# A change to a kernel

A Trainium2 kernel in raw Bass. Each change is traced through the code before it is run; then its result is given, and at the end why.

## The inputs

From the reference program:

~~~python
kernel_name = 'mk_conv_preact_d1_conv_nchw384_946706'
_drawn_inputs = setup_inputs
def setup_inputs(seed: int = 0):
    np.random.seed(seed)
    _w = jnp.asarray
    def _rec_inputs():
        import jax
        import jax.numpy as jnp
        _gk = jax.random.key(seed)
        x = -4.65e-05 + 0.9999 * jax.random.normal(jax.random.fold_in(_gk, 1), (32, 384, 64, 64), jnp.float32)
        return x
    x = _rec_inputs()
    def _L0_conv_setup():
        import jax, jax.numpy as jnp
        from jax import lax
        import numpy as np
        H, W = (64, 64)
        K = 5
        SIGMA = 0.5
        CHAN_PER_POS = 8
        INIT_STRIDE = 16
        BATCH = 32
        def _num_offsets(h, w, s):
            ny = (h - s) // s * 2 + 1
            nx = (w - s) // s * 2 + 1
            return (ny, nx, ny * nx - 1)
        def _displace(x, off_int):
            _, _, _, h, w = x.shape
            def shift_one(xp, dxy):
                dx, dy = (dxy[0], dxy[1])
                ys = jnp.arange(h) - dy
                xs = jnp.arange(w) - dx
                ym = (ys >= 0) & (ys < h)
                xm = (xs >= 0) & (xs < w)
                ysc = jnp.clip(ys, 0, h - 1)
                xsc = jnp.clip(xs, 0, w - 1)
                out = xp[:, :, ysc][:, :, :, xsc]
                return out * (ym[:, None] & xm[None, :]).astype(xp.dtype)
            return jax.vmap(shift_one, in_axes=(1, 0), out_axes=1)(x, off_int)
        key = jax.random.key(seed)
        k1, k2 = jax.random.split(key)
        ny, nx, npos = _num_offsets(H, W, INIT_STRIDE)
        C = npos * CHAN_PER_POS
        x = jax.random.normal(k1, (BATCH, C, H, W), dtype=jnp.float32)
        offs = []
        for ih in range(-(ny // 2), ny // 2 + 1):
            for iw in range(-(nx // 2), nx // 2 + 1):
                if ih == 0 and iw == 0:
                    continue
                offs.append([iw * INIT_STRIDE, ih * INIT_STRIDE])
        offset = jnp.asarray(np.array(offs, dtype=np.float32))
        offset = offset + jax.random.uniform(k2, offset.shape, dtype=jnp.float32, minval=-0.4, maxval=0.4)
        return {'x': x, 'offset': offset}
    _L0_conv_all = _L0_conv_setup()
    _L0_conv_in = {k: v for k, v in _L0_conv_all.items() if k in ('offset', )}
    del _L0_conv_all
    return {
        "x": x,
        "L0_conv_offset": _L0_conv_in["offset"],
    }
def setup_inputs(seed=0):
    import zlib
    import numpy as np
    out = dict(_drawn_inputs(seed))
    spreads = {}
    factors = {}
    for name, (base, spread) in spreads.items():
        noise = np.random.default_rng([zlib.crc32(name.encode()), seed]).standard_normal(out[name].shape)
        drawn = base * np.exp(spread * noise) if base else spread * noise
        out[name] = jnp.asarray(drawn.astype(out[name].dtype))
    for name, factor in factors.items():
        out[name] = (out[name] * factor).astype(out[name].dtype)
    return out
~~~

## The kernel

This version passes the check below. Lines that stand in the diff are not repeated here, as marked.

~~~python
import concourse.bass as bass
from concourse import mybir
from contextlib import ExitStack
F32 = mybir.dt.float32
I32 = mybir.dt.int32
ALU = mybir.AluOpType
ACT = mybir.ActivationFunctionType
AX = mybir.AxisListType
BATCH, CH, HW = 32, 384, 64
P = 128
POSITIONS = 48
B = 2
LANES = 4
R = 4
BLOCKS = HW // R
SUPER = 24
NSUPER = CH // SUPER
Q = SUPER // LANES
POS = 3
QP = Q // POS
GROUPS = 2
QG = Q // GROUPS
ROW = R * HW
STEP = Q * ROW
HALF = QG * ROW
CHUNK = 2 * ROW
CHUNKS = QG
# ... lines 28 to 35 stand in the diff
EPS = 1e-5
ROUND = 12582912.0
FAR = 200.0
OUT = 1024.0
def displaced_conv(nc: bass.Bass, x: bass.AP, offset: bass.AP, out: bass.AP):
    def tiled(a):
        return a.rearrange("(m b) (s q a) (h r) w -> m b s (a h) q (r w)", b=B, s=NSUPER, q=Q, a=LANES, r=R)
    x_t, out_t = tiled(x), tiled(out)
    off_row = offset.rearrange("(o p) k -> o (p k)", o=1)
    with ExitStack() as ctx:
        def sb(name, shape, dt=F32):
            return ctx.enter_context(nc.sbuf_tensor(name, shape, dt))
        def sem(name):
            return ctx.enter_context(nc.semaphore(name))
# ... lines 50 to 65 stand in the diff
        ax = sb("ax", [P, POS, HW])
        lane_i = sb("lane_i", [P, 1], I32)
        lane = sb("lane", [P, 1])
        half_lane = sb("half_lane", [P, 1])
        low_a = sb("low_a", [P, 1])
        low = sb("low", [P, 1])
        image = sb("image", [P, 1])
        same = sb("same", [P, B])
        back = sb("back", [P, 1])
        column_i = sb("column_i", [P, P // B, B], I32)
        column = sb("column", [P, P // B, B])
        grid_i = sb("grid_i", [P, KINDS, HW], I32)
        grid = sb("grid", [P, KINDS, HW])
        src_i = sb("src_i", [P, KINDS], I32)
        src = sb("src", [P, KINDS])
        off = sb("off", [P, POSITIONS, 2])
        offc = sb("offc", [P, POSITIONS, 2])
        rnd_a = sb("rnd_a", [P, POSITIONS, 2])
        rnd = sb("rnd", [P, POSITIONS, 2])
        sub = sb("sub", [P, POSITIONS, 2])
        tap = sb("tap", [P, TAPS, POSITIONS * 2])
        tap_sq = sb("tap_sq", [P, TAPS, POSITIONS * 2])
        tap_e = sb("tap_e", [P, TAPS, POSITIONS * 2])
        tap_sum = sb("tap_sum", [P, POSITIONS, 2])
        tap_inv = sb("tap_inv", [P, POSITIONS, 2])
        shift5 = sb("shift5", [P, POSITIONS, KINDS])
        sub5 = sb("sub5", [P, POSITIONS, KINDS])
        gain = sb("gain", [P, POSITIONS])
        place5 = sb("place5", [P, POSITIONS, KINDS])
        ok_lo = sb("ok_lo", [P, POSITIONS, KINDS])
        ok_hi = sb("ok_hi", [P, POSITIONS, KINDS])
        valid5 = sb("valid5", [P, POSITIONS, KINDS])
        far5 = sb("far5", [P, POSITIONS, KINDS])
        place = sb("place", [P, POSITIONS, KINDS])
        t_int = sb("t_int", [P, POS, KINDS, HW])
        t_full = sb("t_full", [P, POS, KINDS, HW])
        t_isq = sb("t_isq", [P, POS, KINDS, HW])
        t_fsq = sb("t_fsq", [P, POS, KINDS, HW])
        t_exp = sb("t_exp", [P, POS, KINDS, HW])
        t_msk = sb("t_msk", [P, POS, KINDS, HW])
        next_ax = sb("next_ax", [P, POS, HW])
        yp = ctx.enter_context(nc.psum_tensor("yp", [P, LANES, 512], F32))
        xp = ctx.enter_context(nc.psum_tensor("xp", [P, 4, 2, ROW], F32))
        loaded = [sem(f"loaded{i}") for i in range(SLOTS)]
# ... lines 110 to 117 stand in the diff
        norm0_ready = sem("norm0_ready")
        norm1_ready = sem("norm1_ready")
        norm1_free = sem("norm1_free")
        y_done = sem("y_done")
# ... lines 122 to 128 stand in the diff
        prep = sem("prep")
        taps_sq = sem("taps_sq")
        taps_exp = sem("taps_exp")
        dist_ready = sem("dist_ready")
        sq_ready = sem("sq_ready")
        exp_ready = sem("exp_ready")
# ... lines 135 to 146 stand in the diff
            def superblock(c, head=False, tail=False):
                for s in range(STEPS):
                    step(c, s, head, tail)
            superblock(0, head=True)
            with nc_engine[0].Fori(1, NSUPER - 1) as c:
                superblock(c)
            superblock(NSUPER - 1, tail=True)
        nc_engine = [None]
        @block.sync
        def _(sync):
            sync.dma_start(off[:, :, :], off_row.to_broadcast([P, 2 * POSITIONS])).then_inc(off_loaded, 16)
            def load(c, s):
                for b in range(B):
                    sync.dma_start(xin[b:P:B, s], x_t[s, b, c]).then_inc(loaded[s], 16)
            for s in range(SLOTS):
                load(0, s)
            with sync.Fori(1, NSUPER) as c:
                for s in range(SLOTS):
                    sync.wait_ge(stored[s], 16 * B * c)
                    load(c, s)
            for s in range(SLOTS):
                sync.wait_ge(stored[s], 16 * B * NSUPER)
        @block.gpsimd
        def _(pool):
            nc_engine[0] = pool
            for a in range(LANES):
                rows = slice(32 * a, 32 * a + 32)
                pool.iota(grid_i[rows, 0:R, :], pattern=[[1, R], [-1, R], [-R, BLOCKS]], base=0,
                          channel_multiplier=R // B).then_inc(consts, 1)
                pool.iota(src_i[rows, 0:R], pattern=[[1, R]], base=0, channel_multiplier=R // B).then_inc(consts, 1)
                pool.iota(lane_i[rows], pattern=[[0, 1]], base=0, channel_multiplier=1).then_inc(consts, 1)
            pool.wait_ge(consts, 3 * LANES)
            pool.iota(column_i[:], pattern=[[0, P // B], [1, B]], base=0, channel_multiplier=0).then_inc(consts, 1)
            pool.wait_ge(consts, 3 * LANES + 1)
            for q in range(QP):
                rows = slice(64 * q, 64 * q + 64)
                pool.iota(grid_i[rows, R:KINDS, :], pattern=[[0, 1], [-1, HW]], base=0,
                          channel_multiplier=1).then_inc(consts, 1)
                pool.iota(src_i[rows, R:KINDS], pattern=[[0, 1]], base=0, channel_multiplier=1).then_inc(consts, 1)
            pool.wait_ge(consts, IOTAS)
            pool.memset(mhalf[:, :], -0.5).then_inc(filled, 1)
            def whole_distances(c):
                if c is 0:
                    pool.wait_ge(shifts, 1)
                else:
                    pool.wait_ge(made, c)
                pool.tensor_tensor(t_int[:], grid[:, None, :, :].to_broadcast([P, POS, KINDS, HW]),
                                   place[:, bass.ds(POS * c, POS), :].unsqueeze(3).to_broadcast([P, POS, KINDS, HW]),
                                   ALU.add).then_inc(dist_ready, 1)
            def full_distances(c):
                pool.wait_ge(dist_ready, 2 * c + 1)
                pool.tensor_tensor(t_full[:], t_int[:],
                                   sub5[:, bass.ds(POS * c, POS), :].unsqueeze(3).to_broadcast([P, POS, KINDS, HW]),
                                   ALU.add).then_inc(dist_ready, 1)
# ... lines 201 to 239 stand in the diff
                                   rstd[:, cv, col:col + 1], bias[:, cv, col:col + 1],
# ... lines 241 to 265 stand in the diff
            run(step)
        @block.vector
        def _(dve):
            nc_engine[0] = dve
            n = [0]
            def own(ins):
                n[0] += 1
                ins.then_inc(prep, 1)
            def settle():
                dve.wait_ge(prep, n[0])
            def tsc(o, i, s1, s2, op0, op1):
                own(nc.vector.tensor_scalar(o, i, s1, s2, op0, op1))
            def shift_and_fraction():
                dve.wait_ge(consts, IOTAS)
                own(nc.vector.tensor_copy(lane[:], lane_i[:]))
                own(nc.vector.tensor_copy(column[:], column_i[:]))
                own(nc.vector.tensor_copy(grid[:], grid_i[:]))
                own(nc.vector.tensor_copy(src[:], src_i[:]))
                settle()
                tsc(half_lane[:], lane[:], 0.5, -0.25, ALU.mult, ALU.add)
                settle()
                tsc(low_a[:], half_lane[:], ROUND, 0.0, ALU.add, ALU.add)
                settle()
                tsc(low[:], low_a[:], -ROUND, 0.0, ALU.add, ALU.add)
                settle()
                own(nc.vector.scalar_tensor_tensor(out=image[:], in0=low[:], scalar=-2.0, in1=lane[:],
                                                   op0=ALU.mult, op1=ALU.add))
                settle()
                own(nc.vector.tensor_copy(same[:, 1:2], image[:]))
                tsc(same[:, 0:1], image[:], -1.0, 1.0, ALU.mult, ALU.add)
                tsc(back[:], image[:], -float(R // B), 0.0, ALU.mult, ALU.add)
                settle()
                nc.vector.tensor_scalar(ones[:].rearrange("p (n b) -> p n b", b=B), column[:], image[:, 0:1],
                                        1.0 / (CHUNKS * P // B), ALU.is_equal, ALU.mult).then_inc(filled, 1)
                tsc(grid[:, 0:R], grid[:, 0:R], back[:, 0:1], 0.0, ALU.add, ALU.add)
                tsc(src[:, 0:R], src[:, 0:R], back[:, 0:1], 0.0, ALU.add, ALU.add)
                dve.wait_ge(off_loaded, 16)
                tsc(offc[:], off[:], FAR, -FAR, ALU.min, ALU.max)
                settle()
                tsc(rnd_a[:], offc[:], ROUND, 0.0, ALU.add, ALU.add)
                settle()
                tsc(rnd[:], rnd_a[:], -ROUND, 0.0, ALU.add, ALU.add)
                settle()
                own(nc.vector.tensor_tensor(sub[:], offc[:], rnd[:], ALU.subtract))
                for kind in range(KINDS):
                    own(nc.vector.tensor_copy(shift5[:, :, kind], rnd[:, :, 1 if kind < R else 0]))
                settle()
                for kind in range(KINDS):
                    own(nc.vector.tensor_copy(sub5[:, :, kind], sub[:, :, 1 if kind < R else 0]))
                for k in range(TAPS):
                    tsc(tap[:, k, :], sub[:].rearrange("p n k -> p (n k)"), float(k - TAPS // 2), 0.0, ALU.add, ALU.add)
                own(nc.vector.tensor_tensor(place5[:], shift5[:],
                                            src[:, None, :].to_broadcast([P, POSITIONS, KINDS]), ALU.add))
                settle()
                nc.vector.engine_nop().then_inc(taps_sq, 1)
                tsc(ok_lo[:], place5[:], 0.0, 0.0, ALU.is_ge, ALU.add)
                tsc(ok_hi[:], place5[:], float(HW - 1), 0.0, ALU.is_le, ALU.add)
                settle()
                own(nc.vector.tensor_tensor(valid5[:], ok_lo[:], ok_hi[:], ALU.mult))
                settle()
                tsc(far5[:], valid5[:], -OUT, OUT, ALU.mult, ALU.add)
                settle()
# ... lines 328 to 337 stand in the diff
                own(nc.vector.tensor_tensor(gain[:], tap_inv[:, :, 0], tap_inv[:, :, 1], ALU.mult))
                settle()
            def values(c):
                dve.wait_ge(exp_ready, c + 1)
                if c is not 0:
                    dve.wait_ge(next_ax_ready, c)
                    dve.wait_ge(next_ay_ready, B * c)
                nc.vector.scalar_tensor_tensor(out=t_msk[:].rearrange("p a k w -> p (a k w)"),
                                               in0=t_isq[:].rearrange("p a k w -> p (a k w)"), scalar=4.0,
                                               in1=t_exp[:].rearrange("p a k w -> p (a k w)"),
                                               op0=ALU.is_le, op1=ALU.mult).then_inc(made, 1)
            def swap_rows(c):
                if c is not 0:
# ... lines 351 to 413 stand in the diff
                if not start:
                    add_x(t - 1, s_old, 0)
                if more:
                    statistics(c_far, far, 2)
                if not start:
# ... lines 419 to 428 stand in the diff
                add_x(TOTAL - 1, STEPS - 1, part)
        @block.scalar
        def _(act):
            nc_engine[0] = act
            act.wait_ge(taps_sq, 1)
            nc.scalar.activation(tap_sq[:], tap[:], ACT.Square).then_inc(taps_sq, 1)
            act.wait_ge(taps_sq, 2)
            nc.scalar.activation(tap_e[:], tap_sq[:], ACT.Exp, scale=-2.0).then_inc(taps_exp, 1)
            def square(c, part):
                source, target = ((t_int, t_isq), (t_full, t_fsq))[part]
                act.wait_ge(dist_ready, 2 * c + part + 1)
                nc.scalar.activation(target[:], source[:], ACT.Square).then_inc(sq_ready, 1)
            def exponential(c):
                act.wait_ge(sq_ready, 2 * c + 2)
                nc.scalar.activation(t_exp[:], t_fsq[:], ACT.Exp, scale=-2.0).then_inc(exp_ready, 1)
            def fill_rows(c, part):
# ... lines 445 to 459 stand in the diff
                                     ACT.Identity, bias=bias[:, cv, col:col + 1],
                                     scale=rstd[:, cv, col:col + 1]).then_inc(norm0_ready, 1)
            def copy_y(t, v, first):
                act.wait_ge(y_done, t + 1)
                if not first:
                    act.wait_ge(x_done, ADDS * (t - 1))
                nc.scalar.activation(y[:, v].rearrange("p k r a m -> p a (k r) m"),
                                     yp[:, :, 0:POS * P].rearrange("p a (n m) -> p a n m", m=32),
                                     ACT.Copy).then_inc(y_ready, 1)
            square(0, 0)
            square(0, 1)
            exponential(0)
            act.wait_ge(filled, FILLS)
            for part in range(B):
# ... lines 474 to 497 stand in the diff
            run(step)
            for s in range(STEPS - BEHIND, STEPS):
# ... lines 500 to 577 stand in the diff
    import concourse.bacc as _bacc
    from concourse import mybir as _mybir
    from concourse.bass_utils import run_bass_kernel_spmd as _run
    nc = _bacc.Bacc("TRN2", target_bir_lowering=False, num_devices=1)
    arrays, args = {}, []
    for name in _INS:
        a = _np.ascontiguousarray(inputs[name])
        arrays[f"in_{name}_dram"] = a
        args.append(nc.dram_tensor(f"in_{name}_dram", a.shape, _mybir.dt.from_np(a.dtype), kind="ExternalInput").ap())
    args.append(nc.dram_tensor("out_dram", (BATCH, CH, HW, HW), F32, kind="ExternalOutput").ap())
    displaced_conv(nc, *args)
    r = _run(nc, [arrays], core_ids=[0])
    return r.results[0]["out_dram"]
~~~

## The check

Each version is built for the chip and then run in the instruction-level simulator with its race detector on. The run must end, and the outputs must be finite and agree with the reference within bounds. A version can fail by a data race, a semaphore race, a deadlock, NaN or inf, wrong values, a read of memory that it has not written, or a refusal by the build. The simulator fills memory that was never written with NaN and refuses most reads of bytes that still belong to an earlier tile. The race detector takes semaphore waits and drains, with what follows from them, as order. Queue order serves between TensorE's matmuls and transposes, except in the row-tile case below; on another engine it does not order a compute instruction's write after an earlier compute instruction's read, whatever the distance. It also counts as data races, when nothing orders them, two engines on one PSUM bank and 32-partition quadrant, reads included; two matmuls from different row tiles of one tiling mode into one bank and quadrant; and two Pool instructions in which different Q7 cores both read or both write the same 16 partitions, the cores being counted from each operand's start partition. A wait on an engine's compute instruction covers its earlier compute instructions. Most reads of SBUF or PSUM bytes last written under another tensor's name are refused, padding included.

## Change 1, to the kernel above

~~~diff
--- before.py
+++ after.py
@@ -28,8 +28,10 @@
 STEPS = BATCH // B
 TOTAL = NSUPER * STEPS
 SLOTS = 16
-QUAD = 4
-AHEAD = 10
+PAIR = 2
+LEAD = 2
+AHEAD = PAIR * (LEAD + 1)
+RING = 4
 BEHIND = 2
 KINDS = R + 1
 TAPS = 5
@@ -50,16 +52,17 @@
         xin = sb("xin", [P, SLOTS, Q, ROW])
         norm = sb("norm", [P, 2, R, Q * HW])
         y = sb("y", [P, 2, POS, R, LANES, 32])
-        stats = sb("stats", [P, 4, 2, CHUNKS, 3 * GROUPS])
-        both = sb("both", [P, 2, QUAD * GROUPS, 3])
-        mean_sq = sb("mean_sq", [P, 2, QUAD * GROUPS])
-        minus_mean = sb("minus_mean", [P, 2, QUAD * GROUPS])
-        inner = sb("inner", [P, 2, QUAD * GROUPS])
-        spread = sb("spread", [P, 2, QUAD * GROUPS])
-        var = sb("var", [P, 2, QUAD * GROUPS])
-        rstd = sb("rstd", [P, 2, QUAD * GROUPS])
-        bias = sb("bias", [P, 2, QUAD * GROUPS])
-        mhalf = sb("mhalf", [P, QUAD * GROUPS])
+        stats = sb("stats", [P, RING, PAIR, CHUNKS, 3 * GROUPS])
+        summands = sb("summands", [P, PAIR, CHUNKS, 3 * GROUPS])
+        both = sb("both", [P, 2, PAIR * GROUPS, 3])
+        mean_sq = sb("mean_sq", [P, 2, PAIR * GROUPS])
+        minus_mean = sb("minus_mean", [P, 2, PAIR * GROUPS])
+        inner = sb("inner", [P, 2, PAIR * GROUPS])
+        spread = sb("spread", [P, 2, PAIR * GROUPS])
+        var = sb("var", [P, 2, PAIR * GROUPS])
+        rstd = sb("rstd", [P, 2, PAIR * GROUPS])
+        bias = sb("bias", [P, 2, PAIR * GROUPS])
+        mhalf = sb("mhalf", [P, PAIR * GROUPS])
         ones = sb("ones", [P, P])
         next_ay = sb("next_ay", [P, POS, R, P])
         ay = sb("ay", [P, POS, R, P])
@@ -110,8 +113,12 @@
         stored = [sem(f"stored{i}") for i in range(SLOTS)]
         off_loaded = sem("off_loaded")
         bn_done = sem("bn_done")
-        stats_ready = sem("stats_ready")
+        summands_free = sem("summands_free")
+        copied = sem("copied")
+        first_summands = sem("first_summands")
+        summands_ready = sem("summands_ready")
         stat_summed = sem("stat_summed")
+        first_sums = sem("first_sums")
         sums_ready = sem("sums_ready")
         small = sem("small")
         coef_ready = sem("coef_ready")
@@ -122,7 +129,8 @@
         y_ready = sem("y_ready")
         x_started = sem("x_started")
         x_done = sem("x_done")
-        result_ready = sem("result_ready")
+        result0_ready = sem("result0_ready")
+        result1_ready = sem("result1_ready")
         consts = sem("consts")
         filled = sem("filled")
         shifts = sem("shifts")
@@ -135,12 +143,13 @@
         made = sem("made")
         next_ax_ready = sem("next_ax_ready")
         next_ay_ready = sem("next_ay_ready")
-        mats_ready = sem("mats_ready")
+        mats_ready = [sem(f"mats{k}_ready") for k in range(POS)]
         ax_ready = sem("ax_ready")
         block = ctx.enter_context(nc.Block())
         SMALLS = 6
         ADDS = 2
-        MATS = POS
+        PAIRS = TOTAL // PAIR
+        SPARE = 2
         IOTAS = 2 * LANES + 1 + LANES + 2 * 2
         FILLS = 2
         def run(step):
@@ -201,39 +210,51 @@
             def column_matrices(c):
                 pool.wait_ge(made, c + 1)
                 if c is not 0:
-                    pool.wait_ge(ax_ready, c)
+                    pool.wait_ge(ax_ready, STEPS * c)
                 pool.tensor_tensor(next_ax[:], t_msk[:, :, R, :],
                                    gain[:, bass.ds(POS * c, POS)].unsqueeze(2).to_broadcast([P, POS, HW]),
                                    ALU.mult).then_inc(next_ax_ready, 1)
-            def square_means(pair, j):
-                pool.wait_ge(bn_done, 2 * CHUNKS * (pair + 1))
-                means = stats[:, j].rearrange("p t n s -> p (t n) s")
-                pool.tensor_tensor(means[:, :, 0:6:3], means[:, :, 1:6:3], means[:, :, 1:6:3],
-                                   ALU.mult).then_inc(stats_ready, 1)
-            def coefficients(quad, v, used=True):
+            def make_summands(pair, j, early=False):
+                pool.wait_ge(bn_done, PAIR * CHUNKS * (pair + 1))
+                if pair is not 0:
+                    pool.wait_ge(stat_summed, pair)
+                pool.sem_inc(summands_free, 1)
+                source = stats[:, j].rearrange("p t n (g f) -> p (t n g) f", f=3)
+                target = summands[:].rearrange("p t n (g f) -> p (t n g) f", f=3)
+                pool.tensor_scalar(target[:, :, 1:3], source[:, :, 1:3], 1.0, 0.0, ALU.mult, ALU.add).then_inc(copied, 1)
+                pool.wait_ge(copied, pair + 1)
+                ready = pool.tensor_tensor(target[:, :, 0:1], source[:, :, 1:2], source[:, :, 1:2], ALU.mult)
+                if early:
+                    ready.then_inc(first_summands, 1)
+                else:
+                    ready.then_inc(summands_ready, PAIR)
+            def coefficients(pair, v, early=False, used=True):
                 mean = both[:, v, :, 1]
-                pool.wait_ge(sums_ready, 2 * (quad + 1))
+                if early:
+                    pool.wait_ge(first_sums, pair + 1)
+                else:
+                    pool.wait_ge(sums_ready, PAIR * (pair - 1))
                 if used:
-                    pool.wait_ge(norm0_ready, QUAD * (quad - 1))
-                    pool.wait_ge(norm1_ready, QUAD * (quad - 1))
+                    pool.wait_ge(norm0_ready, PAIR * (pair - 1))
+                    pool.wait_ge(norm1_ready, PAIR * (pair - 1))
                 pool.tensor_tensor(mean_sq[:, v], mean, mean, ALU.mult).then_inc(small, 1)
                 pool.tensor_scalar(minus_mean[:, v], mean, -1.0, 0.0, ALU.mult, ALU.add).then_inc(small, 1)
                 pool.tensor_scalar(inner[:, v], both[:, v, :, 2], 2.0 / CHUNK, EPS, ALU.mult,
                                    ALU.add).then_inc(small, 1)
-                pool.wait_ge(small, SMALLS * quad + 3)
+                pool.wait_ge(small, SMALLS * pair + 3)
                 pool.tensor_tensor(spread[:, v], inner[:, v], both[:, v, :, 0], ALU.add).then_inc(small, 1)
-                pool.wait_ge(small, SMALLS * quad + 4)
+                pool.wait_ge(small, SMALLS * pair + 4)
                 pool.tensor_tensor(var[:, v], spread[:, v], mean_sq[:, v], ALU.subtract).then_inc(small, 1)
-                pool.wait_ge(small, SMALLS * quad + 5)
+                pool.wait_ge(small, SMALLS * pair + 5)
                 pool.tensor_tensor(rstd[:, v], var[:, v], mhalf[:, :], ALU.pow).then_inc(small, 1)
-                pool.wait_ge(small, SMALLS * quad + 6)
+                pool.wait_ge(small, SMALLS * pair + 6)
                 pool.tensor_tensor(bias[:, v], minus_mean[:, v], rstd[:, v], ALU.mult).then_inc(coef_ready, 1)
-            def normalise(t, s, quad, first=False):
-                pool.wait_ge(coef_ready, quad + 1)
+            def normalise(t, s, pair, first=False):
+                pool.wait_ge(coef_ready, pair + 1)
                 if not first:
                     pool.wait_ge(y_done, t - 1)
                 pool.sem_inc(norm1_free, 1)
-                cv, col = s // QUAD % 2, GROUPS * (s % QUAD) + 1
+                cv, col = s // PAIR % 2, GROUPS * (s % PAIR) + 1
                 cols = slice(QG * HW, 2 * QG * HW)
                 pool.tensor_scalar(norm[:, s % 2, :, cols].rearrange("p r (q w) -> p q r w", w=HW),
                                    xin[:, s, QG:].rearrange("p q (r w) -> p q r w", w=HW),
@@ -241,25 +262,26 @@
                                    ALU.mult, ALU.add).then_inc(norm1_ready, 1)
             whole_distances(0)
             full_distances(0)
-            square_means(0, 0)
-            square_means(1, 1)
-            coefficients(0, 0, used=False)
+            make_summands(0, 0, early=True)
+            coefficients(0, 0, early=True, used=False)
+            normalise(0, 0, 0, first=True)
             column_matrices(0)
-            normalise(0, 0, 0, first=True)
-            square_means(2, 2)
-            square_means(3, 3)
+            make_summands(1, 1, early=True)
             def step(c, s, head, tail):
-                t, quad = STEPS * c + s, QUAD * c + s // QUAD
+                t, p = STEPS * c + s, STEPS // PAIR * c + s // PAIR
                 if not (tail and s == STEPS - 1):
-                    normalise(t + 1, (s + 1) % STEPS, QUAD * c + (s + 1) // QUAD, first=head and s == 0)
-                if s % 2 == 0 and not (tail and s // 2 + 4 >= STEPS // 2):
-                    square_means(STEPS // 2 * c + s // 2 + 4, s // 2 % 4)
-                if s % QUAD == 1 and not (tail and s // QUAD + 1 >= STEPS // QUAD):
-                    coefficients(quad + 1, (s // QUAD + 1) % 2, used=not (head and s < QUAD))
+                    normalise(t + 1, (s + 1) % STEPS, STEPS // PAIR * c + (s + 1) // PAIR, first=head and s == 0)
+                if head and s == 0:
+                    coefficients(1, 1, early=True, used=False)
+                if not (tail and s // PAIR + LEAD >= STEPS // PAIR):
+                    if s % PAIR == 0:
+                        make_summands(p + LEAD, (s // PAIR + LEAD) % RING)
+                    else:
+                        coefficients(p + LEAD, (s // PAIR + LEAD) % 2)
                 if not tail:
                     if s == 2:
                         whole_distances(c + 1)
-                    if s == 3:
+                    if s == 4:
                         full_distances(c + 1)
                     if s == 10:
                         column_matrices(c + 1)
@@ -328,10 +350,11 @@
                 own(nc.vector.tensor_tensor(place[:], shift5[:], far5[:], ALU.add))
                 settle()
                 nc.vector.engine_nop().then_inc(shifts, 1)
-            def all_gains():
+            def gain_sums():
                 dve.wait_ge(taps_exp, 1)
                 own(nc.vector.tensor_reduce(tap_sum[:].rearrange("p n k -> p (n k)"),
                                             tap_e[:].rearrange("p t m -> p m t"), AX.X, ALU.add))
+            def all_gains():
                 settle()
                 own(nc.vector.reciprocal(tap_inv[:], tap_sum[:]))
                 settle()
@@ -351,63 +374,70 @@
                     dve.wait_ge(y_done, STEPS * c)
                 dve.wait_ge(next_ay_ready, B * (c + 1))
                 for k in range(POS):
-                    nc.vector.tensor_copy(ay[:, k], next_ay[:, k]).then_inc(mats_ready, 1)
+                    nc.vector.tensor_copy(ay[:, k], next_ay[:, k]).then_inc(mats_ready[k], STEPS)
             def swap_columns(c):
                 dve.wait_ge(next_ax_ready, c + 1)
                 if c is not 0:
                     dve.wait_ge(x_done, ADDS * STEPS * c)
-                nc.vector.tensor_copy(ax[:], next_ax[:]).then_inc(ax_ready, 1)
+                nc.vector.tensor_copy(ax[:], next_ax[:]).then_inc(ax_ready, STEPS)
             def statistics(c, s, n, pair=None):
                 if n == 0:
                     dve.wait_ge(loaded[s], 16 * B * (c + 1))
                 if pair is not None:
-                    dve.wait_ge(stat_summed, pair - 3)
-                nc.vector.bn_stats(stats[:, s // 2 % 4, s % 2, n, :],
+                    if isinstance(pair, int) and pair < RING + LEAD:
+                        dve.wait_ge(first_summands, pair - RING + 1)
+                    else:
+                        dve.wait_ge(summands_ready, PAIR * (pair - RING + 1 - LEAD))
+                nc.vector.bn_stats(stats[:, s // PAIR % RING, s % PAIR, n, :],
                                    xin[:, s].rearrange("p (g q) f -> p q f g", g=GROUPS)[:, n]).then_inc(bn_done, 1)
-            def sums(pair, j, read=None):
-                n = 2 * GROUPS
-                if read is not None:
-                    dve.wait_ge(coef_ready, read)
+            def sums(pair, v, early=False, read=False):
+                if read:
+                    dve.wait_ge(coef_ready, pair - 1)
                 dve.wait_ge(stat_summed, pair + 1)
-                nc.vector.tensor_reduce(both[:, j // 2, n * (j % 2):n * (j % 2 + 1)].rearrange("p (t g) f -> p t (g f)", t=2),
-                                        xp[:, 3, 1, 0:n * 9].rearrange("p (t n e) -> p t e n", t=2, n=CHUNKS),
-                                        AX.X, ALU.add).then_inc(sums_ready, 1)
+                ready = nc.vector.tensor_reduce(
+                    both[:, v].rearrange("p (t g) f -> p t (g f)", t=PAIR),
+                    xp[:, 3, 1, 0:PAIR * GROUPS * 9].rearrange("p (t n e) -> p t e n", t=PAIR, n=CHUNKS), AX.X, ALU.add)
+                if early:
+                    ready.then_inc(first_sums, 1)
+                else:
+                    ready.then_inc(sums_ready, PAIR)
             def add_x(t, s, part):
                 dve.wait_ge(x_done, ADDS * t + part + 1)
                 if part == 0:
                     at = xin[:, s, 4:6, :]
-                    nc.vector.tensor_tensor(at, xp[:, 2:4, 0], at, ALU.add).then_inc(result_ready, 1)
+                    nc.vector.tensor_tensor(at, xp[:, 2:4, 0], at, ALU.add).then_inc(result0_ready, 1)
                 else:
                     at = xin[:, s, 0:4, :].rearrange("p (k h) f -> p h k f", h=QP)
-                    nc.vector.tensor_tensor(at, xp[:, 0:2], at, ALU.add).then_inc(result_ready, 1)
-            shift_and_fraction()
-            for s in range(QUAD):
+                    nc.vector.tensor_tensor(at, xp[:, 0:2], at, ALU.add).then_inc(result1_ready, 1)
+            def all_statistics(s):
                 for part in range(CHUNKS):
                     statistics(0, s, part)
-            sums(0, 0)
-            sums(1, 1)
+            shift_and_fraction()
+            nc.vector.engine_nop().then_inc(result0_ready, SPARE)
+            nc.vector.engine_nop().then_inc(result1_ready, SPARE)
+            all_statistics(0)
+            all_statistics(1)
+            gain_sums()
+            sums(0, 0, early=True)
             all_gains()
             values(0)
+            all_statistics(2)
             swap_columns(0)
             swap_rows(0)
-            for s in range(QUAD, 2 * QUAD):
-                for part in range(CHUNKS):
-                    statistics(0, s, part)
-            for s in range(2 * QUAD, AHEAD):
-                for part in range(CHUNKS):
-                    statistics(0, s, part, pair=4 if part == 0 and s == 2 * QUAD else None)
-            sums(2, 2)
-            sums(3, 3)
-            nc.vector.engine_nop().then_inc(result_ready, ADDS)
+            all_statistics(3)
+            sums(1, 1, early=True)
+            all_statistics(4)
+            all_statistics(5)
             def step(c, s, head, tail):
-                t, quad = STEPS * c + s, QUAD * c + s // QUAD
+                t, p = STEPS * c + s, STEPS // PAIR * c + s // PAIR
                 start = head and s == 0
                 far = (s + AHEAD) % STEPS
                 c_far = c + (s + AHEAD) // STEPS
                 more = not (tail and s + AHEAD >= STEPS)
                 s_old = (s - 1) % SLOTS
+                ring_used = far % PAIR == 0 and not (head and s + AHEAD < PAIR * RING)
                 if more:
-                    statistics(c_far, far, 0, STEPS // 2 * c + (s + AHEAD) // 2 if far % 2 == 0 else None)
+                    statistics(c_far, far, 0, p + LEAD + 1 if ring_used else None)
                     statistics(c_far, far, 1)
                 if s == STEPS - 1 and not tail:
                     swap_rows(c + 1)
@@ -419,10 +449,9 @@
                     add_x(t - 1, s_old, 1)
                 if s == 0 and not head:
                     swap_columns(c)
-                if s % 2 == 0 and not (tail and s // 2 + 4 >= STEPS // 2):
-                    sums(STEPS // 2 * c + s // 2 + 4, s // 2 % 4,
-                         read=quad + 1 if s % QUAD == 0 else None)
-                if not tail and s == 8:
+                if s % PAIR == 0 and not (tail and s // PAIR + LEAD >= STEPS // PAIR):
+                    sums(p + LEAD, (s // PAIR + LEAD) % 2, read=True)
+                if not tail and s == 9:
                     values(c + 1)
             run(step)
             for part in range(ADDS):
@@ -445,15 +474,15 @@
                 if part == 0:
                     act.wait_ge(made, c + 1)
                     if c is not 0:
-                        act.wait_ge(mats_ready, MATS * c)
+                        act.wait_ge(mats_ready[POS - 1], STEPS * c)
                 nc.scalar.activation(next_ay[:].rearrange("p n r (m b) -> p n (r m) b", b=B)[:, :, :, part],
                                      t_msk[:, :, 0:R].rearrange("p n r m -> p n (r m)"), ACT.Identity,
                                      scale=same[:, part:part + 1]).then_inc(next_ay_ready, 1)
-            def normalise(t, s, quad, first):
-                act.wait_ge(coef_ready, quad + 1)
+            def normalise(t, s, pair, first):
+                act.wait_ge(coef_ready, pair + 1)
                 if not first:
                     act.wait_ge(y_done, t - 1)
-                cv, col = s // QUAD % 2, GROUPS * (s % QUAD)
+                cv, col = s // PAIR % 2, GROUPS * (s % PAIR)
                 cols = slice(0, QG * HW)
                 nc.scalar.activation(norm[:, s % 2, :, cols].rearrange("p r (q w) -> p q r w", w=HW),
                                      xin[:, s, 0:QG].rearrange("p q (r w) -> p q r w", w=HW),
@@ -474,24 +503,25 @@
                 fill_rows(0, part)
             normalise(0, 0, 0, True)
             def store(c, s, t):
-                act.wait_ge(result_ready, ADDS * (t + 2))
+                act.wait_ge(result0_ready, SPARE + t + 1)
+                act.wait_ge(result1_ready, SPARE + t + 1)
                 for b in range(B):
                     act.dma_start(out_t[s, b, c], xin[b:P:B, s]).then_inc(stored[s], 16)
             def step(c, s, head, tail):
                 t = STEPS * c + s
-                nxt = (s + 1) % STEPS
-                q_next = QUAD * c + (s + 1) // QUAD
                 if not (tail and s == STEPS - 1):
-                    normalise(t + 1, nxt, q_next, head and s == 0)
+                    normalise(t + 1, (s + 1) % STEPS, STEPS // PAIR * c + (s + 1) // PAIR, head and s == 0)
                 copy_y(t, s % 2, head and s <= 1)
                 if s >= BEHIND:
                     store(c, s - BEHIND, t - BEHIND)
                 elif not head:
                     store(c - 1, s - BEHIND + STEPS, t - BEHIND)
                 if not tail:
-                    if 4 <= s < 6:
-                        square(c + 1, s - 4)
+                    if s == 4:
+                        square(c + 1, 0)
                     if s == 6:
+                        square(c + 1, 1)
+                    if s == 7:
                         exponential(c + 1)
                     if 10 <= s < 10 + B:
                         fill_rows(c + 1, s - 10)
@@ -500,78 +530,87 @@
                 store(NSUPER - 1, s, TOTAL - STEPS + s)
         @block.tensor
         def _(pe):
-            def sum_stats(pair, j, t=None):
-                pe.wait_ge(stats_ready, pair + 1)
-                if t is not None:
-                    pe.wait_ge(result_ready, ADDS * t + 1)
-                if pair is not 0:
-                    pe.wait_ge(sums_ready, pair)
-                nc.tensor.matmul(xp[:, 3, 1, 0:2 * GROUPS * 9], ones[:, :],
-                                 stats[:, bass.ds(j, 1)].rearrange("p v t g s -> p (v t g s)"),
+            def sum_stats():
+                nc.tensor.matmul(xp[:, 3, 1, 0:PAIR * GROUPS * 9], ones[:, :],
+                                 summands[:].rearrange("p t n s -> p (t n s)"),
                                  start=True, stop=True).then_inc(stat_summed, 1)
-            def y_products(t, v, first=False, c=None):
-                if not first:
-                    pe.wait_ge(y_ready, t)
-                for k in range(POS):
-                    if k < GROUPS:
-                        pe.wait_ge((norm0_ready, norm1_ready)[k], t + 1)
-                    if c is not None:
-                        pe.wait_ge(mats_ready, MATS * c + k + 1)
-                    for r in range(R):
-                        for m in range(2):
-                            cols, outs = slice(P * k + 64 * m, P * k + 64 * m + 64), slice(64 * m, 64 * m + 64)
-                            for a in range(LANES):
-                                rows = slice(32 * a, 32 * a + 32)
-                                last = nc.tensor.matmul(yp[outs, a, P * k:P * (k + 1)], norm[rows, v, r, cols],
-                                                        ay[rows, k, r, :], start=(r == 0), stop=(r == R - 1))
-                last.then_inc(y_done, 1)
-            def x_products(t, v, pair=None, column_set=None):
-                pe.wait_ge(result_ready, ADDS * t + 1)
-                if pair is not None:
-                    pe.wait_ge(sums_ready, pair + 1)
-                if column_set is not None:
-                    pe.wait_ge(ax_ready, column_set)
-                pe.wait_ge(y_ready, t + 1)
+            def y_product(k, v):
+                for r in range(R):
+                    for a in range(LANES):
+                        rows = slice(32 * a, 32 * a + 32)
+                        last = nc.tensor.matmul(yp[:, a, P * k:P * (k + 1)], norm[rows, v, r, P * k:P * (k + 1)],
+                                                ay[rows, k, r, :], start=(r == 0), stop=(r == R - 1))
+                if k == POS - 1:
+                    last.then_inc(y_done, 1)
+            def x_product(k, v):
+                for r in range(R):
+                    for h, m in ((0, 0), (1, 0), (0, 1), (1, 1)):
+                        rows, outs = slice(64 * h, 64 * h + 64), slice(64 * m, 64 * m + 64)
+                        last = nc.tensor.matmul(xp[outs, 2 * (k // 2) + h, k % 2, HW * r:HW * (r + 1)],
+                                                y[rows, v, k, r].rearrange("p a m -> p (a m)")[:, outs], ax[rows, k],
+                                                start=True, stop=True)
+                if k > 0:
+                    last.then_inc(x_done, 1)
+            def x_products(v, results):
                 pe.sem_inc(x_started, 1)
-                for k in (2, 0, 1):
-                    if k == 0:
-                        pe.wait_ge(result_ready, ADDS * (t + 1))
-                        pe.sem_inc(x_started, 1)
-                    for r in range(R):
-                        for h, m in ((0, 0), (1, 0), (0, 1), (1, 1)):
-                            rows, outs = slice(64 * h, 64 * h + 64), slice(64 * m, 64 * m + 64)
-                            last = nc.tensor.matmul(xp[outs, 2 * (k // 2) + h, k % 2, HW * r:HW * (r + 1)],
-                                                    y[rows, v, k, r].rearrange("p a m -> p (a m)")[:, outs], ax[rows, k],
-                                                    start=True, stop=True)
-                    if k > 0:
-                        last.then_inc(x_done, 1)
-            def two_steps(c, i, j, first=False, more=True):
-                t = STEPS * c + 2 * i
-                pair = STEPS // 2 * c + i + 4 if more else None
-                y_products(t, 0, first, c)
-                if not first:
-                    x_products(t - 1, 1)
+                x_product(2, v)
+                pe.wait_ge(result1_ready, results)
+                pe.sem_inc(x_started, 1)
+                x_product(0, v)
+                x_product(1, v)
+            def begin_y(number, evicted):
+                if evicted is not None:
+                    pe.wait_ge(y_ready, evicted)
+                pe.wait_ge(norm0_ready, number)
+                pe.wait_ge(mats_ready[0], number)
+                y_product(0, 0)
+            def two_steps(one, head=False, more=True, last=False):
+                two, three = one + 1, one + 2
+                if not isinstance(one, int):
+                    two, three = pe.snap(two), pe.snap(three)
+                pe.wait_ge(norm1_ready, one)
+                pe.wait_ge(mats_ready[1], one)
+                y_product(1, 0)
+                pe.wait_ge(mats_ready[2], one)
+                y_product(2, 0)
+                if not head:
+                    pe.wait_ge(result0_ready, one)
+                    x_products(1, one)
+                    if more:
+                        pe.wait_ge(summands_ready, one)
+                        pe.wait_ge(result0_ready, two)
+                        sum_stats()
+                pe.wait_ge(y_ready, one)
+                pe.wait_ge(norm0_ready, two)
+                y_product(0, 1)
+                pe.wait_ge(norm1_ready, two)
+                y_product(1, 1)
+                y_product(2, 1)
+                if head:
+                    pe.wait_ge(first_summands, LEAD)
+                    sum_stats()
+                    pe.wait_ge(first_sums, LEAD)
+                    pe.wait_ge(summands_ready, one)
+                    sum_stats()
                 if more:
-                    sum_stats(pair, j, None if first else t)
-                y_products(t + 1, 1)
-                x_products(t, 0, pair, c + 1)
+                    pe.wait_ge(sums_ready, one)
+                pe.wait_ge(ax_ready, one)
+                pe.wait_ge(result0_ready, two)
+                x_products(0, two)
+                if not last:
+                    begin_y(three, two)
             pe.wait_ge(filled, FILLS)
-            for j in range(4):
-                sum_stats(j, j)
-            two_steps(0, 0, 0, first=True)
-            with pe.Fori(1, 4) as j:
-                two_steps(0, j, j)
-            with pe.Fori(0, 4) as j:
-                two_steps(0, j + 4, j)
-            with pe.Fori(1, NSUPER - 1) as c:
-                with pe.Fori(0, 2) as h:
-                    with pe.Fori(0, 4) as j:
-                        two_steps(c, 4 * h + j, j)
-            with pe.Fori(0, 4) as j:
-                two_steps(NSUPER - 1, j, j)
-            with pe.Fori(0, 4) as j:
-                two_steps(NSUPER - 1, j + 4, j, more=False)
-            x_products(TOTAL - 1, 1)
+            pe.wait_ge(first_summands, 1)
+            sum_stats()
+            begin_y(1, None)
+            two_steps(1, head=True)
+            with pe.Fori(PAIR + 1, PAIR * (PAIRS - LEAD) + 1, PAIR) as one:
+                two_steps(one)
+            for p in range(PAIRS - LEAD, PAIRS):
+                two_steps(PAIR * p + 1, more=False, last=p == PAIRS - 1)
+            pe.wait_ge(y_ready, TOTAL)
+            pe.wait_ge(result0_ready, TOTAL + 1)
+            x_products(1, TOTAL + 1)
 _INS = ["x", "L0_conv_offset"]
 def kernel(**inputs):
     import numpy as _np
~~~

### Trace

1. The hunks, in order.
- Constants: `QUAD` goes; PAIR=2, LEAD=2, AHEAD=6, RING=4.
- Buffers: `stats` is a ring of 4 pairs, `summands` is new, coefficient tiles shrink to 4 columns.
- Semaphores: `summands_ready`, `first_summands`, `copied`, `summands_free`, `first_sums` are new; `result_ready` splits in two; `mats_ready` becomes three. PAIRS=128, SPARE=2.
- Pool: `make_summands` replaces `square_means`; coefficients go per pair; `full_distances` moves to s=4.
- DVE: `gain_sums` is split off; `mats_ready` and `ax_ready` rise by 16; new waits in `statistics` and `sums`; new prologue; `values` moves to s=9.
- ACT: new waits in `fill_rows` and `store`; squares at s=4 and 6, `exponential` at 7.
- PE: y matmuls take 128 columns; one flat loop over `one`=2p+1, with t=2p.

2. Is `summands` fully written before the matmul reads it? `target[:, :, 1:3]` is copied and `target[:, :, 0:1]` gets the squared mean, for all 12 (t, n, g) rows: 36 columns, matching `0:PAIR * GROUPS * 9`. The signalling instruction waits on `copied` at pair+1, so it covers the copy. The source is covered by `bn_done` ≥ 6(pair+1). Both instructions are SBUF-only on 128 partitions, so each Q7 core keeps its own 16. The single buffer is rewritten after `stat_summed` ≥ pair, the matmul of pair-1.

3. Ring reuse. At even s, `far` belongs to pair p+3 and overwrites pair p-1. Head s=0: pair 3, a fresh slot, `ring_used` false. s=2: pair 4 waits `first_summands` ≥ 1 (pair 0). s=4: pair 5 waits ≥ 2 (pair 1). s=6: pair 6 waits `summands_ready` ≥ 2, which pair 2 supplies. After pair q that semaphore holds 2(q-1); the wait 2(pair-5) is q=pair-4. The slot `s // PAIR % RING` agrees across superblocks since 4 divides 8.

4. PSUM bank 3 (`xp[:, 3, 1]`; each first index is 512 fp32, one bank). The Trainium skill page "PSUM — Partial Sum Buffer" says to guard by bank and quadrant, not by address.
- `sum_stats` at trip p waits `result0_ready` ≥ 2p+2 = SPARE + t adds, so add 0 of step t-1, the DVE reader of banks 2 and 3, is complete.
- It waits `summands_ready` ≥ 2p+1, met only at 2p+2, pair p+2.
- The previous reduce finished under the previous trip's `sums_ready` wait.
- `x_products(0, two)` follows `sums_ready` ≥ 2p+1, the reduce of pair p+2.
- Head: the pair-1 matmul has no direct wait on reduce 0. `norm0_ready` ≥ 1 follows `coef_ready` ≥ 1, which follows `first_sums` ≥ 1, so the chain orders it. Pair 2 waits `first_sums` ≥ 2.
- p=126, 127 have no sums; pair 127 was waited at p=125.

5. `yp` and `y`. Row tile a writes only bank a, now on all four quadrants, 128 columns. Each k group starts and ends before the next `start`, so cleared bits harm no open group. `y_product(0, 1)` for step t+1 waits `y_ready` ≥ t+1. `begin_y(three, two)` for step t+2 waits ≥ t+2, the copy of t+1. `x_products(1, one)` for step t-1 lost its own `y_ready` wait; the preceding `begin_y` waited ≥ t, which is that copy. `y_done` stays on the last matmul of k=2, and matmuls complete in order by the skill page "TensorE: Matmul & The Clock Gate".

6. Result counts. Step t-1 needs the adds of t-2: 2+(t-1) = `one`. Step t needs 2+t = `two`. At p=1, `one`=3 is the add of step 0. The end waits 257 = add of step 254, with `y_ready` 256. `Fori(3, 253, 2)` gives p=1..125, then 253 and 255. `store` waits SPARE+t+1 on both semaphores. All counts land on the intended instruction.

7. Coefficients. `sums(pair)` writes `both[:, v]` after `coef_ready` ≥ pair-1, when pair-2 has been read. `coefficients(p+2)` waits `sums_ready` ≥ 2(p+1), and both norm semaphores ≥ 2p+2, so the readers of `rstd` and `bias` for pair p are done. `minus_mean[:, v]`, read by the bias instruction of pair p, is covered by Pool's own `normalise` wait on `coef_ready` ≥ p+2 just before. Calls run 0, 1, 2, …, so `SMALLS * pair` holds.

8. Matrices. `mats_ready[k]` and `ax_ready` hold 16(c+1) after swap c. Step 16c waits 16c+1, met only by swap c; later steps wait up to 16c+15. `fill_rows(c)` and `column_matrices(c)` wait 16c, swap c-1. Each semaphore has one incrementing engine, and a wait inside a jump is met by one increment. `all_gains` opens with `settle()`, covering the reduce in `gain_sums`.

9. Can the prologue lock? Pool summands 0 → PE sum → DVE `sums(0)` → Pool coefficients 0, normalise 0. `values(0)` → `column_matrices(0)` and `fill_rows` → swaps. `make_summands(1)` needs `bn_done` 12, reached by `all_statistics(3)` before DVE blocks in `sums(1)`. PE reaches sum 1 after norms 1 and 2 and `y_ready` 1; Pool's normalise 1 follows summands 1 and precedes `coefficients(1)`. Statistics 4 and 5 give 18 for pair 2, and DVE step 0 reduces it. Every wait is reachable.

10. Steady state. Summands p+2 need statistics to step t+5, issued in DVE step t-1. Coefficients p+2 are made in Pool step t+1 and first used for step t+4. At s=15 `swap_rows` waits `y_done` 16(c+1); PE issues y(15) before x(14), and `begin_y` comes after x(14), so add 14 is not starved. The chain distances (2, 4) → squares (4, 6) → exp (7) → `values` (9) → fills (10, 11) runs forward. `values` sits behind add 8, which needs x(8) and only norms and copies of steps up to 9. Reloads are stored at step s+2 and needed at s+10. No cycle appears.

11. Build. SBUF shrinks apart from 144 bytes per partition for `summands`; PSUM stays at 8 banks; nine more semaphores stay below the 256 on the core, of which some are reserved. Two forms are new: compute increments of 16 and `pe.snap` on an expression. The skill page "Trainium Kernel Development and Optimization" gives 1 for compute increments; whether the builder refuses more, the Trainium skill does not say. Both remain a residual risk, not a shown fault.

12. No unordered access, miscount or cycle was found. The riskiest access is the PE write into bank 3 between DVE's add and its reduce, closed by `pe.wait_ge(result0_ready, two)` and `pe.wait_ge(sums_ready, one)`. A refusal over step 11 is the main remaining possibility. The version is expected to pass.

Verdict before the run: it passes the check (chance of passing: 77 in 100).

### Result

The version passed the check. It also gave the right result on a Trainium2 chip.

## Why change 1 passed

A near version failed with a data race:

~~~text
RaceCondition: Single-core race (core 0)
READ(y) without proper synchronization with prior op WRITE(y) which is Activation instruction #1100, but this READ is only synchronized with Activation instructions through #1097.
Prior Instruction I-2683 : ACT Activation wait:S[x_done]>=508 out=[dt.float32@y_set+1536:[[3072, 128], [32, 4], [128, 12], [1, 32]]] in=[dt.float32@yp_set:[[2048, 128], [512, 4], [1, 384]], 0, 1, 0] func=ActivationFunctionType.Copy  update:S[y_ready]++1
[cut]
~~~

From that version to this one:

~~~diff
--- before.py
+++ after.py
@@ -609,4 +609,5 @@
             for p in range(PAIRS - LEAD, PAIRS):
                 two_steps(PAIR * p + 1, more=False, last=p == PAIRS - 1)
+            pe.wait_ge(y_ready, TOTAL)
             pe.wait_ge(result0_ready, TOTAL + 1)
             x_products(1, TOTAL + 1)
~~~

The change moves the `y_ready` wait out of `x_products`, where `pe.wait_ge(y_ready, t + 1)` protected every step. Even steps are now covered by `pe.wait_ge(y_ready, one)`. Odd steps are covered by the wait in `begin_y(three, two)` at the end of the trip before the one whose `x_products(1, one)` reads them. The last trip skips `begin_y` (`if not last`), so its highest wait is 255, the copy of step 254. The closing `x_products(1, TOTAL + 1)` reads `y[rows, 1, …]`, which ScalarE writes in `copy_y` of step 255. Only `pe.wait_ge(y_ready, TOTAL)`, a wait for 256, orders that pair.

The near version lacks that line, and its message names this write. `x_done >= 508` is `ADDS * (t - 1)` at t=255, and `y_set+1536` is half v=1 (3·4·4·32 elements). The reader is not named in the printed part. Only `x_product` reads `y`, `x_done >= 508` puts the reads through step 253 before this write, and step 254 reads half v=0, so the reader lies in the closing `x_products`. The remaining `result0_ready` wait of 257 follows the add of step 254, which says nothing about copy 255.

The rule is that a read on one engine needs a semaphore wait that covers the other engine's write. The message applies it, and the Trainium skill page "Trainium Architecture — The Big Picture" says engines synchronise only through semaphores. This version was also right on the chip; the near version on a chip: not run.

The trace in hindsight. Steps 5 and 6 decided it: step 5 saw the lost `y_ready` wait, and step 6 closed the tail with 256. Step 12 ranked the PSUM write as riskiest, not this read of `y`.

Step 10, "only norms and copies of steps up to 9", is false. In the head superblock x(8) also waits `sums_ready` ≥ 9, which needs pair 6 from Pool's `make_summands` and DVE's `sums` at s=8. That work precedes s=9, so no cycle follows.

Step 11, "nine more semaphores", is false: ten are added and three removed, seven net. Its "Two forms are new" also misses a third, the `pe.Fori` with a step argument.

The result settles step 11's open doubts: increments of 16 and `pe.snap` built and ran correctly.

To carry over. When a wait moves from inside a routine into the prologue of the next loop trip, check the last trip, where that prologue is skipped. The closing call then needs its own wait on the producer's final count.
